# A change to a kernel

A Trainium2 kernel in raw Bass. Each change is traced through the code before it is run; then its result is given, and at the end why.

## The inputs

From the reference program:

~~~python
kernel_name = 'mk_vit_tower_cls_d2_tok_img1024_r4_f848ba'
~~~

The reference program's inputs, by name, type and shape:

~~~text
x: float32 [16, 3, 96, 96]
cls_tok: float32 [1, 1, 256]
L0_tok_W: float32 [256, 768]
L0_tok_b: float32 [256]
L0_tok_cls_token: float32 [1, 1, 256]
L0_tok_pos_embed: float32 [1, 37, 256]
L0_attn_Wq: float32 [256, 256]
L0_attn_Wk: float32 [256, 256]
L0_attn_Wv: float32 [256, 256]
L0_attn_Wo: float32 [256, 256]
L0_attn_lambda_q1: float32 [16]
L0_attn_lambda_k1: float32 [16]
L0_attn_lambda_q2: float32 [16]
L0_attn_lambda_k2: float32 [16]
L0_attn_ln_w: float32 [32]
L0_attn_ln_b: float32 [32]
L0_ffn_weight: float32 [256, 256]
L0_ffn_disha: float32 [64, 256]
L1_attn_q_proj: float32 [256, 256]
L1_attn_k_proj: float32 [256, 256]
L1_attn_v_proj: float32 [256, 256]
L1_attn_o_proj: float32 [256, 256]
L1_ffn_W_router: float32 [256, 4]
L1_ffn_W1: float32 [4, 256, 1024]
L1_ffn_b1: float32 [4, 1024]
L1_ffn_Wo: float32 [1024, 256]
L1_ffn_bo: float32 [256]
L1_ffn_ln_gamma: float32 [256]
L1_ffn_ln_beta: float32 [256]
~~~

## The kernel

This version passes the check below. Parts that the changes do not touch are left out, as marked.

~~~python
from contextlib import ExitStack
import math
import numpy as np
import concourse.bass as bass
from concourse import mybir
F32 = mybir.dt.float32
F32R = mybir.dt.float32r
BF16 = mybir.dt.bfloat16
ALU = mybir.AluOpType
ACT = mybir.ActivationFunctionType
AX = mybir.AxisListType.X
P = 128
B, CIN, IMG, PATCH = 16, 3, 96, 16
NP = IMG // PATCH
PD = CIN * PATCH * PATCH
S = NP * NP + 2
E = 256
EC = E // P
PC = PD // P
G = 2
GB = B // G
TT = 102
GT = 3
GN = GT * TT
NT = G * GT
N = G * GN
H0, D0 = 8, 16
H1, D1 = 16, 16
HC = H1 // EC
KT = 3
KC = -(-H1 // KT)
KR = KT * S
VW = D1 + 1
NX = 4
FF = 1024
FC = FF // P
PAIRS = B // 2
HALF = 64
LAMBDA_INIT = 0.8 - 0.6 * math.exp(-0.3 * 12)
RMS_EPS, LN_EPS, LN_EPS_OUT = 1e-8, 1e-5, 1e-12
SCALE0 = 1.0 / D0 ** 0.25
SCALE1 = 1.0 / D1 ** 0.5
MASKED = -1e30
NORMS = 5
NV = 4
ROWS = 3 + NP * NP + 1
PAIR_EARLY = {NT: 0, NT + 1: 1}
KEYS_EARLY = {(NT - 1, 0): (0, (0, 1, 2)), (NT - 1, 1): (0, (3, 4, 5)), (NT - 1, 2): (0, (6, 7)),
              (NT - 1, 3): (1, (0, 1, 2)), (NT - 1, 4): (1, (3, 4, 5, 6, 7))}
QK_LATE = {0: (0, 1), 1: (2, 3)}
KEYS_LATE = {1: 0, 2: 1}
def route_steps(slot):
    return [(i, slot - 2 * i) for i in reversed(range(GT)) if 0 <= slot - 2 * i < 4]
def pair_routes(p, half):
    return route_steps(2 * (p - PAIRS // G) + half) if p >= PAIRS // G else []
def tower_kernel(nc, patches, tok_w, rows, sel, wqkv, rope, lam, lnwb, wo0, wf, disha, wq1, wk1, wv1,
                 wo1, hmask, vmask, vones, causal, rowsel, ident_in, wr, w1, b1, low, wo2, tail, out):
    with ExitStack() as ctx:
        def sb(name, shape, dt=F32):
            return ctx.enter_context(nc.sbuf_tensor(name, shape, dt))
        def sem(name):
            return ctx.enter_context(nc.semaphore(name))
        bank = [ctx.enter_context(nc.psum_tensor(f"bank{i}", [P, 512], F32)) for i in range(8)]
# ... lines 64 to 81 left out
        low_sb = sb("low_sb", [2 * NX, 2])
        wo2_sb = sb("wo2_sb", [P, FC, E])
        tail_sb = sb("tail_sb", [P, 3 * E + NX])
        bo_sb = tail_sb[:, 0:E]
# ... lines 86 to 102 left out
        lnwb_s = sb("lnwb_s", [P, 2])
        pool_b = sb("pool_b", [P, FC * N])
        hT = pool_b[:, :].rearrange("p (c n) -> p c n", c=FC)
        patches_sb = pool_b[:, 0:PC * N].rearrange("p (t c n) -> p t c n", t=NT, c=PC)
        ms = sb("ms", [P, 2, 2, H0])
# ... lines 108 to 120 left out
        def sb_early(name, shape, dt=F32):
            return early.enter_context(nc.sbuf_tensor(name, shape, dt))
# ... lines 123 to 194 left out
        ot_done, ot_copied = sem("ot_done"), sem("ot_copied")
        logit_done, oh_ready, ohb_done = sem("logit_done"), sem("oh_ready"), sem("ohb_done")
        xm_ready, ohT_copied = sem("xm_ready"), sem("ohT_copied")
        w_hi_ready, w_lo_ready, b1_ready = sem("w_hi_ready"), sem("w_lo_ready"), sem("b1_ready")
        x3_split = sem("x3_split")
        ff_done, ff_ready, y_done = sem("ff_done"), sem("ff_ready"), sem("y_done")
        xbo_ready, hb_ready, yo_ready, y_taken = sem("xbo_ready"), sem("hb_ready"), sem("yo_ready"), sem("y_taken")
        def tile_cols(t):
            return slice(t * TT, (t + 1) * TT)
        def pair_cols(p, i):
            b = 2 * p + i
            at = (b // GB) * GN + (b % GB) * S
            return slice(at, at + S)
# ... lines 208 to 236 left out
        def _(pe):
            mm = nc.tensor.matmul
            def turn(k, t, src, psum, rows_=TT):
                for c in range(EC):
                    last = nc.tensor.transpose(psum[:, c * P:c * P + rows_], src[0:rows_, c * P:(c + 1) * P],
                                               ident[0:rows_, 0:rows_])
                last.then_inc(turned[k], 1)
            def project(t):
                pe.wait_ge(d_patch[t], 16)
                if t:
                    pe.wait_ge(h_ready, t)
                for c in range(PC):
                    mm(bank[2][0:TT, 0:E], patches_sb[:, t, c, :], tok_w_sb[:, c, :],
                       start=(c == 0), stop=False)
                mm(bank[2][0:TT, 0:E], sel_sb[:, tile_cols(t)], rows_sb[:, :],
                   start=False, stop=True).then_inc(proj_done, 1)
# ... lines 253 to 280 left out
            def to_ffn(t):
                pe.wait_ge(xn_ready[1], t + 1)
                turn(2, t, xn[:, t, :], bank[5])
                pe.wait_ge(copied[2], t + 1)
                pe.wait_ge(wo_added, t + 1)
                for c in range(EC):
                    last = mm(bank[3][0:TT, 0:E], xTf[:, c, :], wf_sb[:, c, :], start=(c == 0), stop=(c == EC - 1))
                last.then_inc(ffn_done, 1)
            def to_second(t):
                pe.wait_ge(xn_ready[2], t + 1)
                if t:
                    pe.wait_ge(copied[3], t)
                turn(3, t, xn[:, t, :], bank[6])
            def qk_unit(g, i, o):
                w, c_out = (wq1_sb, i) if i < EC else (wk1_sb, i - EC)
                if g and i == 0:
                    pe.wait_ge(copied[3], NT)
                if g and i >= EC:
                    pe.wait_ge(qk1_copied, EC + i + 1)
                for c in range(EC):
                    last = mm(o[:, 0:GN], w[:, c, c_out * P:(c_out + 1) * P],
                              x1T[:, c, g * GN:(g + 1) * GN], start=(c == 0), stop=(c == EC - 1))
                last.then_inc(qk1_done, 1)
            def values(p):
                pe.wait_ge(x3_ready, p + 1)
                if p:
                    pe.wait_ge(v1_copied, p)
                for i in range(2):
                    for c in range(EC):
                        last = mm(bank[7][0:KR, i * E:(i + 1) * E],
                                  x3[:, p % 2, i, c, :, :].rearrange("p j k -> p (j k)"), wv1_sb[:, c, :],
                                  start=(c == 0), stop=(c == EC - 1))
                last.then_inc(v1_done, 1)
            def scores(p):
                g = 2 * p // GB
                pe.wait_ge(qk1_copied, 2 * EC * (g + 1))
                if p:
                    pe.wait_ge(s1_sub, p)
                for c in range(EC):
                    o = bank[c][:, 0:HC * S]
                    mm(o, rowsel_sb[:, :], causal_sb[:, :].unsqueeze(1).to_broadcast([S, HC, S]),
                       start=True, stop=False, skip_group_check=True)
                    for i in range(2):
                        b = (2 * p + i) % GB
                        last = mm(bank[c][HALF * i:HALF * i + S, 0:HC * S], qT[:, g, c, b * S:(b + 1) * S],
                                  km[g][:, c, b, :, :], start=False, stop=(i == 1), skip_group_check=True)
                last.then_inc(s1_done, 1)
            def turn_probs(p):
                pe.wait_ge(p1_ready, p + 1)
                if p:
                    pe.wait_ge(pv_copied, p)
                else:
                    pe.wait_ge(ffn_added, NT)
                pf = prob[:, p % 2, :, :, :].rearrange("p c h k -> p (c h k)")
                for c in range(KC):
                    r = KR if c < KC - 1 else S
                    last = nc.tensor.transpose(bank[2 + c // 4][0:r, (c % 4) * P:(c % 4 + 1) * P],
                                               pf[:, c * KR:c * KR + r], ident[:, :])
                last.then_inc(pt_done, 1)
            def mix_values(p):
                pe.wait_ge(pt_copied_a, p + 1)
                pe.wait_ge(pt_copied_v, p + 1)
                pe.wait_ge(v1_copied, p + 1)
                for c in range(KC):
                    r, w = (KR, KT * VW) if c < KC - 1 else (S, VW)
                    at = (c % 4) * 2 * KT * VW
                    o = bank[2 + c // 4][0:HALF + S, at:at + 2 * KT * VW].rearrange("p (i w) -> p i w", i=2)
                    last = mm(o[:, :, 0:w], pT[0:r, p % 2, c, 0:HALF + S],
                              vb[0:r, p % 2, c, :, :, :].rearrange("p i j w -> p i (j w)")[:, :, 0:w],
                              start=True, stop=True)
                last.then_inc(pv_done, 1)
            def turn_mixed(p):
                pe.wait_ge(on_ready, p + 1)
                if p:
                    pe.wait_ge(ot_copied, p)
                for c in range(EC):
                    last = nc.tensor.transpose(bank[4][:, c * P:(c + 1) * P], on[:, p % 2, c * P:(c + 1) * P],
                                               ident[:, :])
                last.then_inc(ot_done, 1)
            def route(t, step_):
                if step_ == 0:
                    if t % GT == 0:
                        pe.wait_ge(ot_copied, (t // GT + 1) * PAIRS // G)
                        pe.wait_ge(qk1_copied, 2 * EC * G)
                    if t:
                        pe.wait_ge(copied[4], t)
                    for c in range(EC):
                        last = mm(bank[5][0:TT, 0:E], aT1[:, c, tile_cols(t)], wo1_sb[:, c, :],
                                  start=(c == 0), stop=(c == EC - 1))
                    last.then_inc(wo1_done, 1)
                elif step_ == 1:
                    pe.wait_ge(xn_ready[3], t + 1)
                    turn(4, t, xn[:, t, :], bank[5])
                elif step_ == 2:
                    pe.wait_ge(copied[4], t + 1)
                    if t:
                        pe.wait_ge(xm_ready, t)
                        pe.wait_ge(ohT_copied, t)
                    for c in range(EC):
                        last = mm(bank[6][0:TT, 0:NX], x3T[:, c, tile_cols(t)], wr_sb[:, c, :],
                                  start=(c == 0), stop=(c == EC - 1))
                    last.then_inc(logit_done, 1)
                else:
                    pe.wait_ge(oh_ready, t + 1)
                    for e in range(NX):
                        mm(bank[6][:, e * TT:(e + 1) * TT], oh[0:TT, t % 2, 0, e:e + 1].to_broadcast([TT, P]),
                           identb[0:TT, 0:TT], start=True, stop=True)
                    mm(bank[6][0:2 * NX, NX * TT:NX * TT + TT],
                       oh[0:TT, t % 2, :, :].rearrange("p a x -> p (a x)"), identb[0:TT, 0:TT],
                       start=True, stop=True).then_inc(ohb_done, 1)
            for s_, n in ((d_tok, 16), (d_rows, 16), (d_sel, 16)):
                pe.wait_ge(s_, n)
            project(0)
            project(1)
            pe.wait_ge(d_id, 16)
            pe.wait_ge(d_qkv, 16)
            for t in range(-1, NT + 2):
                if t in PAIR_EARLY:
                    scores(PAIR_EARLY[t])
                    values(PAIR_EARLY[t])
                if 1 <= t <= NT:
                    to_wo(t - 1)
                if t >= 2:
                    to_second(t - 2)
                if t == NT - 1:
                    pe.wait_ge(qkv_copied, 2 * NT)
                    qk_unit(0, EC + 1, bank[4])
                    qk_unit(0, 1, bank[0])
                if t + 1 < NT:
                    to_qkv(t + 1)
                if 2 <= t + 2 < NT:
                    project(t + 2)
                if 1 <= t <= NT:
                    to_ffn(t - 1)
                if t == NT - 2:
                    pe.wait_ge(d_l1, 16 * 8)
                    pe.wait_ge(copied[3], GT)
                    qk_unit(0, EC, bank[7])
                    qk_unit(0, 0, bank[2])
            for p in range(PAIRS):
                ahead = 1 <= p < PAIRS - 1
                if ahead:
                    scores(p + 1)
                turn_probs(p)
                if ahead:
                    values(p + 1)
                for i in QK_LATE.get(p, ()):
                    qk_unit(1, i, bank[5 + i % 2])
                if p:
                    turn_mixed(p - 1)
                for i, step_ in pair_routes(p, 0):
                    route(i, step_)
                mix_values(p)
                for i, step_ in pair_routes(p, 1):
                    route(i, step_)
            turn_mixed(PAIRS - 1)
            pe.wait_ge(d_w1, 32)
            def experts(g, f):
                n = g * FC + f
                cols = slice(g * GN, (g + 1) * GN)
                if f == 0:
                    pe.wait_ge(xm_ready, GT * (g + 1))
                    pe.wait_ge(ohT_copied, GT * (g + 1))
                if n >= 2:
                    pe.wait_ge(ff_ready, n - 1)
                if n == 0:
                    pe.wait_ge(b1_ready, 1)
                o = bank[n % 2][:, 0:GN]
                mm(o, b1_parts[:, f * P:(f + 1) * P], ohT[:, cols], start=True, stop=False)
                for w, x in ((w_hi, xm_hi), (w_hi, xm_lo), (w_lo, xm_hi)):
                    if w is w_hi:
                        pe.wait_ge(w_hi_ready, n + 1)
                    else:
                        pe.wait_ge(w_lo_ready, n + 1)
                    for e in range(NX):
                        for c in range(EC):
                            last = mm(o, w[:, n % 2, c * NX + e, :], x[:, c, e, cols], start=False,
                                      stop=(w is w_lo and e == NX - 1 and c == EC - 1))
                last.then_inc(ff_done, 1)
            def down(t):
                pe.wait_ge(ff_ready, FC * (t // GT + 1))
                if t >= 2:
                    pe.wait_ge(y_taken, t - 1)
                for f in range(FC):
                    last = mm(bank[2 + t % 2][0:TT, 0:E], hT[:, f, tile_cols(t)], wo2_sb[:, f, :],
                              start=(f == 0), stop=(f == FC - 1))
                last.then_inc(y_done, 1)
            for f in range(FC):
                experts(0, f)
                for i, step_ in route_steps(f):
                    route(GT + i, step_)
            for f in range(FC):
                experts(1, f)
                if f % 2 and f // 2 < GT:
                    down(f // 2)
            for t in range(GT, NT):
                down(t)
        @block.scalar
        def _(act):
            fn = nc.scalar.activation
            def turn_out(k, t, psum, dst, **affine):
                act.wait_ge(turned[k], t + 1)
                fn(dst, psum[:, 0:EC * P].rearrange("p (c n) -> p c n", c=EC)[:, :, 0:TT],
                   ACT.Identity if affine else ACT.Copy, **affine).then_inc(copied[k], 1)
            def h_copy(t):
                act.wait_ge(proj_done, t + 1)
                fn(h[0:TT, t, :], bank[2][0:TT, 0:E], ACT.Copy).then_inc(h_ready, 1)
            def qkv_out(t):
                act.wait_ge(qkv_done, t + 1)
                if t >= 1:
                    act.wait_ge(rope_ready, t)
                if t >= 2:
                    act.wait_ge(prodv_ready, t - 1)
                    act.wait_ge(att_ready, t - 1)
                fn(qk[0:TT, :], bank[0][0:TT, :], ACT.Copy).then_inc(qkv_copied, 1)
                fn(v0[0:TT, t % 2, :], bank[1][0:TT, 0:E], ACT.Copy).then_inc(qkv_copied, 1)
            def exps(t):
                act.wait_ge(s0_ready, t + 1)
                fn(s0[0:TT], s0[0:TT], ACT.Exp, scale=SCALE0).then_inc(p0_ready, 1)
            def squares(t):
                act.wait_ge(att_ready, t + 1)
                fn(attsq[0:TT, :], att[0:TT, :], ACT.Square).then_inc(sq_ready, 1)
            def queries_out(g, c, psum, n):
                act.wait_ge(qk1_done, n)
                fn(qT[:, g, c, :], psum[:, 0:GN], ACT.Copy).then_inc(qk1_copied, 1)
            def keys_out(g, c, psum, n, heads=range(HC)):
                act.wait_ge(qk1_done, n)
                src = psum[:, 0:GB * S].rearrange("p (b k) -> p b k", b=GB)
                for j in heads:
                    last = fn(km[g][:, c, :, j, :], src, ACT.Copy, scale=hmask_sb[:, j:j + 1])
                if HC - 1 in heads:
                    last.then_inc(qk1_copied, 1)
            def keys_late(c, heads):
                keys_out(1, c, bank[5 + c], 3 * EC + c + 1, heads)
            def keys_early(t, place):
                if (t, place) in KEYS_EARLY:
                    c, heads = KEYS_EARLY[t, place]
                    keys_out(0, c, bank[(7, 4)[c]], (1, 3)[c], heads)
            def probs(p):
                act.wait_ge(s1_sub, p + 1)
                x = prob[:, p % 2, :, :, :]
                fn(x, x, ACT.Exp, scale=SCALE1).then_inc(p1_ready, 1)
            def probs_out(p):
                act.wait_ge(pt_done, p + 1)
                if p >= 2:
                    act.wait_ge(pv_done, p - 1)
                fn(pT[:, p % 2, 0:4, :], bank[2][0:KR, :].rearrange("p (c n) -> p c n", c=4),
                   ACT.Copy).then_inc(pt_copied_a, 1)
            def mixed_out(p):
                act.wait_ge(pv_done, p + 1)
                if p >= 2:
                    act.wait_ge(on_ready, p - 1)
                for i in range(2):
                    rows_ = slice(HALF * i, HALF * i + S)
                    o = bank[2][rows_, 0:8 * KT * VW].rearrange("p (c i w) -> p c i w", c=4, i=2)
                    fn(oc[rows_, p % 2, 0:4 * KT, :].rearrange("p (c j) w -> p c (j w)", c=4), o[:, :, i, :], ACT.Copy)
                    at = i * KT * VW
                    fn(oc[rows_, p % 2, 4 * KT:5 * KT, :].rearrange("p j w -> p (j w)"),
                       bank[3][rows_, at:at + KT * VW], ACT.Copy)
                    at += 2 * KT * VW
                    last = fn(oc[rows_, p % 2, 5 * KT, :], bank[3][rows_, at:at + VW], ACT.Copy)
                last.then_inc(pv_copied, 1)
            def mixed_turned(p):
                act.wait_ge(ot_done, p + 1)
                at = pair_cols(p, 0).start
                fn(aT1[:, :, at:at + 2 * S].rearrange("p c (i n) -> p c i n", i=2),
                   bank[4][:, 0:EC * P].rearrange("p (c i n) -> p c i n", c=EC, i=2)[:, :, :, 0:S],
                   ACT.Copy).then_inc(ot_copied, 1)
            def route(t, step_):
                if step_ == 1:
                    turn_out(4, t, bank[5], x3T[:, :, tile_cols(t)])
                elif step_ == 3:
                    act.wait_ge(xm_ready, t + 1)
                    fn(ohT[:, tile_cols(t)], bank[6][0:2 * NX, NX * TT:NX * TT + TT], ACT.Copy).then_inc(ohT_copied, 1)
            def weights_up(n):
                if n >= 2:
                    act.wait_ge(ff_done, n - 1)
                f = n % FC
                fn(w_hi[:, n % 2, :, :], w1_sb[:, :, :, f * P:(f + 1) * P].rearrange("p c x n -> p (c x) n"),
                   ACT.Copy).then_inc(w_hi_ready, 1)
            h_copy(0)
            h_copy(1)
            for t in range(-1, NT + 2):
                if 1 <= t <= NT:
                    if t == 1:
                        act.wait_ge(dve_setup, 1)
                    turn_out(1, t - 1, bank[5], aT[:, :, :], scale=lnwb_s[:, 0:1], bias=lnwb_s[:, 1:2])
                keys_early(t, 0)
                if 0 <= t < NT:
                    exps(t)
                keys_early(t, 1)
                if t >= 2:
                    turn_out(3, t - 2, bank[6], x1T[:, :, tile_cols(t - 2)])
                keys_early(t, 2)
                if t in PAIR_EARLY:
                    probs(PAIR_EARLY[t])
                if t + 1 < NT:
                    turn_out(0, t + 1, bank[4], xT0[:, :, :])
                    qkv_out(t + 1)
                if t == -1:
                    act.wait_ge(s_lam, 1)
                    fn(lam_e[:, :], lam_e[:, :], ACT.Exp).then_inc(s_lame, 1)
                if 0 <= t < NT:
                    squares(t)
                keys_early(t, 3)
                if 2 <= t + 2 < NT:
                    h_copy(t + 2)
                if 1 <= t <= NT:
                    turn_out(2, t - 1, bank[5], xTf[:, :, :])
                keys_early(t, 4)
                if t == NT - 2:
                    queries_out(0, 0, bank[2], 2)
                elif t == NT - 1:
                    queries_out(0, 1, bank[0], 2 * EC)
            for p in range(PAIRS):
                probs_out(p)
                if 1 <= p < PAIRS - 1:
                    probs(p + 1)
                elif p:
                    act.wait_ge(d_w1, 32)
                    weights_up(0)
                for i in range(EC if p == 0 else 0):
                    queries_out(1, i, bank[5 + i], 2 * EC + i + 1)
                if p in KEYS_LATE:
                    keys_late(KEYS_LATE[p], range(HC // 2))
                if p:
                    mixed_turned(p - 1)
                for i, step_ in pair_routes(p, 0):
                    route(i, step_)
                mixed_out(p)
                if p in KEYS_LATE:
                    keys_late(KEYS_LATE[p], range(HC // 2, HC))
                for i, step_ in pair_routes(p, 1):
                    route(i, step_)
            mixed_turned(PAIRS - 1)
            def experts(g, f):
                n = g * FC + f
                act.wait_ge(ff_done, n + 1)
                fn(hT[:, f, g * GN:(g + 1) * GN], bank[n % 2][:, 0:GN], ACT.Gelu).then_inc(ff_ready, 1)
            for f in range(FC):
                weights_up(f + 1)
                experts(0, f)
                for i, step_ in route_steps(f):
                    route(GT + i, step_)
            for f in range(FC):
                if f + 1 < FC:
                    weights_up(FC + f + 1)
                experts(1, f)
        @block.vector
        def _(dve):
            tt, ts, red = nc.vector.tensor_tensor, nc.vector.tensor_scalar, nc.vector.tensor_reduce
            count = [0]
            r = slice(0, TT)
            def mark(ins):
                count[0] += 1
                ins.then_inc(s_v, 1)
                return count[0]
            def need(n):
                dve.wait_ge(s_v, n)
            def step(ins):
                need(mark(ins))
            def moments_1(k, t, src):
                return mark(nc.vector.bn_stats(stats[r, k, t, :], src))
            def moments_2(k, t, n):
                need(n)
                return mark(nc.vector.bn_aggr(mean[r, k, t, :], stats[r, k, t, :]))
            def moments_3(k, t, n, eps):
                need(n)
                ts(vare[r, k, t, :], mean[r, k, t, 1:2], eps, None, ALU.add).then_inc(var_ready[k], 1)
            def moments(k, t, src, eps):
                moments_3(k, t, moments_2(k, t, moments_1(k, t, src)), eps)
            def normed(k, t, src, dst):
                dve.wait_ge(rstd_ready[k], t + 1)
                ts(dst, src, mean[r, k, t, 0:1], rstd[r, k, t, :], ALU.subtract, ALU.mult).then_inc(xn_ready[k], 1)
            def prepare():
                dve.wait_ge(d_small, 16 * 7)
                step(tt(lam_p[:], lam_sb[:, :, 0, :], lam_sb[:, :, 1, :], ALU.mult))
                red(lam_e[:, :], lam_p[:], AX, ALU.add).then_inc(s_lam, 1)
                step(ts(lnwb_s[:, :], lnwb_sb[:, :], 1.0 - LAMBDA_INIT, None, ALU.mult))
                dve.wait_ge(s_lame, 1)
                step(tt(neg_lam[:], lam_e[:, 1:2], lam_e[:, 0:1], ALU.subtract))
                step(ts(neg_lam[:], neg_lam[:], -LAMBDA_INIT, None, ALU.add))
                nc.vector.memset(oc[:], 1.0).then_inc(dve_setup, 1)
            def halves(x):
                return x.rearrange("p (n a d) -> p n a d", n=H0, a=2)
            q, k_ = halves(qk_c[r, 0:E]), halves(qk_c[r, E:2 * E])
            av = att[r, :].rearrange("p (n e) -> p n e", n=H0)
            mx, sm, rc = (small[r, i] for i in range(3))
            def added(k, t, done, psum, gone):
                dve.wait_ge(done, t + 1)
                tt(h[r, t, :], h[r, t, :], psum[r, 0:E], ALU.add).then_inc(gone, 1)
                dve.wait_ge(gone, t + 1)
                moments(k, t, h[r, t, :], LN_EPS)
            def softmax_in(p):
                dve.wait_ge(s1_done, p + 1)
                if p >= 2:
                    dve.wait_ge(pt_done, p - 1)
                for c in range(EC):
                    sc = bank[c][:, 0:HC * S].rearrange("p (h k) -> p h k", h=HC)
                    m = smx[:, p % 2, c, :]
                    step(red(m, sc, AX, ALU.max))
                    last = tt(prob[:, p % 2, c], sc, m.unsqueeze(2).to_broadcast([P, HC, S]), ALU.subtract)
                last.then_inc(s1_sub, 1)
            def values(p):
                dve.wait_ge(v1_done, p + 1)
                if p >= 2:
                    dve.wait_ge(pv_done, p - 1)
                nf = KC - 1
                for i in range(2):
                    src = bank[7][0:KR, i * E:i * E + nf * KT * D1].rearrange("p (c j e) -> p c j e", c=nf, j=KT)
                    tt(vb[:, p % 2, 0:nf, i, :, 0:D1], src, vmask_sb[:, :, :].unsqueeze(1).to_broadcast([KR, nf, KT, D1]),
                       ALU.mult)
                    last = nc.vector.tensor_copy(vb[0:S, p % 2, nf, i, 0, 0:D1],
                                                 bank[7][0:S, i * E + nf * KT * D1:(i + 1) * E])
                last.then_inc(v1_copied, 1)
# ... lines 696 to 754 left out
                       .to_broadcast([TT, NV, 2 * D0, H0]), ALU.mult).then_inc(prodv_mine, 1)
                if before:
                    dve.wait_ge(wo_done, t)
                    tt(h[r, t - 1, :], h[r, t - 1, :], bank[3][r, 0:E], ALU.add).then_inc(wo_added, 1)
                if here:
                    dve.wait_ge(prodv_mine, t + 1)
                    red(av[:, 0:NV, :], prodv[r, 0:NV], AX, ALU.add)
                if before:
                    dve.wait_ge(wo_added, t)
                    moments(1, t - 1, h[r, t - 1, :], LN_EPS)
                if here:
                    dve.wait_ge(prodv_ready, t + 1)
                    red(av[:, NV:H0, :], prodv[r, NV:H0], AX, ALU.add).then_inc(att_ready, 1)
                if before:
                    normed(1, t - 1, h[r, t - 1, :], xn[r, t - 1, :])
                if after:
                    dve.wait_ge(qkv_copied, 2 * t + 4)
                    cos = rope_sb[r, t + 1, 0, :].unsqueeze(1).to_broadcast([TT, 4 * H0, D0])
                    turned_c = mark(tt(qk_c[r, :].rearrange("p (g d) -> p g d", d=D0),
                                       qk[r, :].rearrange("p (g d) -> p g d", d=D0), cos, ALU.mult))
                if here:
                    dve.wait_ge(sq_ready, t + 1)
                    step(red(ms[r, t % 2, 0, :], attsq[r, :].rearrange("p (n e) -> p n e", n=H0), AX, ALU.add))
                    ts(ms[r, t % 2, 0, :], ms[r, t % 2, 0, :], 1.0 / (2 * D0), RMS_EPS,
                       ALU.mult, ALU.add).then_inc(ms_ready, 1)
                if after:
                    need(turned_c)
                    dve.wait_ge(rope_s_ready, t + 2)
                    tt(qk_c[r, :], qk_c[r, :], qk_s[r, :], ALU.add).then_inc(rope_ready, 1)
                if after:
                    dve.wait_ge(rope_ready, t + 2)
            def probs_out(p):
                dve.wait_ge(pt_done, p + 1)
                nc.vector.tensor_copy(pT[:, p % 2, 4, :], bank[3][0:KR, 0:P])
                nc.vector.tensor_copy(pT[0:S, p % 2, 5, :], bank[3][0:S, P:2 * P]).then_inc(pt_copied_v, 1)
            def mixed(p):
                dve.wait_ge(pv_copied, p + 1)
                if p >= 2:
                    dve.wait_ge(ot_done, p - 1)
                if p:
                    dve.wait_ge(on_ready, p)
                step(nc.vector.reciprocal(orc[:, :], oc[:, p % 2, :, D1]))
                tt(on[:, p % 2, :].rearrange("p (h e) -> p h e", h=H1), oc[:, p % 2, :, 0:D1],
                   orc[:, :].unsqueeze(2).to_broadcast([P, H1, D1]), ALU.mult).then_inc(on_ready, 1)
            def route(t, step_):
                if step_ == 0:
                    added(3, t, wo1_done, bank[5], wo1_added)
                elif step_ == 1:
                    normed(3, t, h[r, t, :], xn[r, t, :])
                elif step_ == 2:
                    dve.wait_ge(logit_done, t + 1)
                    step(red(lmax[r, :], bank[6][r, 0:NX], AX, ALU.max))
                    step(nc.vector.scalar_tensor_tensor(out=lcand[r, :], in0=bank[6][r, 0:NX], scalar=lmax[r, :],
                                                        in1=tie_sb[r, :], op0=ALU.is_equal, op1=ALU.mult))
                    step(red(lmax[r, :], lcand[r, :], AX, ALU.max))
                    ts(oh[r, t % 2, 0, :], lcand[r, :], lmax[r, :], None, ALU.is_equal)
                    ts(oh[r, t % 2, 1, :], lcand[r, :], lmax[r, :], None, ALU.is_equal).then_inc(oh_ready, 1)
                    dve.wait_ge(oh_ready, t + 1)
                else:
                    dve.wait_ge(ohb_done, t + 1)
                    dve.wait_ge(x3_split, t + 1)
                    for x, src in ((xm_hi, x3_hi[:].bitcast(F32)), (xm_lo, x3_lo)):
                        for c in range(EC):
                            last = tt(x[:, c, :, tile_cols(t)],
                                      bank[6][:, 0:NX * TT].rearrange("p (x n) -> p x n", x=NX),
                                      src[:, t % 2, c, :].unsqueeze(1).to_broadcast([P, NX, TT]), ALU.mult)
                    last.then_inc(xm_ready, 1)
            def bias_parts():
                step(nc.vector.tensor_copy(b1_parts[:, :], b1_sb[:, :]))
                step(ts(b1_sb[:, :], b1_sb[:, :], low_sb[:, 0:1], None, ALU.mult))
                nc.vector.scalar_tensor_tensor(out=b1_parts[:, :], in0=b1_parts[:, :].bitcast(F32),
                                               scalar=low_sb[:, 1:2], in1=b1_sb[:, :],
                                               op0=ALU.mult, op1=ALU.add).then_inc(b1_ready, 1)
            def weights_low(n):
                dve.wait_ge(w_hi_ready, n + 1)
                f = n % FC
                tt(w_lo[:, n % 2, :, :], w1_sb[:, :, :, f * P:(f + 1) * P].rearrange("p c x n -> p (c x) n"),
                   w_hi[:, n % 2, :, :].bitcast(F32), ALU.subtract).then_inc(w_lo_ready, 1)
            dve.wait_ge(d_rope, 16)
            attend(-1)
            prepare()
            for t in range(NT + 2):
                attend(t)
            for p in range(PAIRS):
                ahead = 1 <= p < PAIRS - 1
                if ahead:
                    softmax_in(p + 1)
                if p == PAIRS // G:
                    dve.wait_ge(d_tail, 16)
                probs_out(p)
                if ahead:
                    values(p + 1)
                elif p:
                    weights_low(0)
                for i, step_ in pair_routes(p, 0):
                    route(i, step_)
                for i, step_ in pair_routes(p, 1):
                    if step_ == 1:
                        route(i, step_)
                mixed(p)
                if p == 2:
                    bias_parts()
                for i, step_ in pair_routes(p, 1):
                    if step_ == 3:
                        route(i, step_)
            def finish(t):
                dve.wait_ge(y_done, t + 1)
                dve.wait_ge(xbo_ready, t + 1)
                tt(y[r, t % 2, :], bank[2 + t % 2][r, 0:E], xbo[r, t % 2, :], ALU.add).then_inc(y_taken, 1)
                dve.wait_ge(y_taken, t + 1)
                moments(4, t, y[r, t % 2, :], LN_EPS_OUT)
                normed(4, t, y[r, t % 2, :], y[r, t % 2, :])
                dve.wait_ge(xn_ready[4], t + 1)
                step(tt(y[r, t % 2, :], y[r, t % 2, :], gamma_sb[r, :], ALU.mult))
                dve.wait_ge(hb_ready, t + 1)
                if t >= 2:
                    dve.wait_ge(d_out[t % 2], 16 * (t // 2))
                tt(yo[r, t % 2, :], y[r, t % 2, :], hb[r, t % 2, :], ALU.add).then_inc(yo_ready, 1)
                dve.wait_ge(yo_ready, t + 1)
            for f in range(FC):
                weights_low(f + 1)
                for i, step_ in route_steps(f):
                    route(GT + i, step_)
            for f in range(FC):
                if f + 1 < FC:
                    weights_low(FC + f + 1)
                if f % 2 == 0 and 2 <= f and f // 2 - 1 < GT:
                    finish(f // 2 - 1)
            for t in range(GT, NT):
                finish(t)
        @block.gpsimd
        def _(pool):
            tt = nc.gpsimd.tensor_tensor
            r = slice(0, TT)
            nc.gpsimd.memset(expo[:, :], -0.5).then_inc(s_p, 1)
            for g in range(G):
                nc.gpsimd.memset(aT1[:, :, g * GN + GB * S:(g + 1) * GN], 0.0)
            pool.wait_ge(d_id, 16)
            nc.gpsimd.tensor_copy(identb[:, :], ident[:, :])
            pool.wait_ge(d_small, 16 * 7)
            nc.gpsimd.tensor_copy(causal_sb[:, :], causal_f[:, :])
            nc.gpsimd.tensor_copy(rowsel_sb[:, :], rowsel_f[:, :])
            pool.wait_ge(d_w0, 32)
            tt(wf_sb[:], wf_sb[:], disha_sb[:, :].unsqueeze(1).to_broadcast([P, EC, E]), ALU.add).then_inc(s_setup, 1)
            pool.wait_ge(s_p, 1)
            def power(k, t):
                pool.wait_ge(var_ready[k], t + 1)
                tt(rstd[r, k, t, :], vare[r, k, t, :], expo[r, 0:1], ALU.pow).then_inc(rstd_ready[k], 1)
            q = qk_c[r, 0:E].rearrange("p (n a d) -> p n a d", n=H0, a=2)
            k_ = qk_c[r, E:2 * E].rearrange("p (n a d) -> p n a d", n=H0, a=2)
            def products(t):
                pool.wait_ge(rope_ready, t + 1)
                tt(prod[r, 1], q[:, :, 1, :].unsqueeze(2).to_broadcast([TT, H0, H0, D0]),
                   k_[:, :, 1, :].unsqueeze(1).to_broadcast([TT, H0, H0, D0]), ALU.mult).then_inc(prod1_ready, 1)
            def value_products(t):
                pool.wait_ge(amix_ready, t + 1)
                nv = H0 - NV
                tt(prodv[r, NV:H0], amix[r, NV:H0].unsqueeze(2).to_broadcast([TT, nv, 2 * D0, H0]),
                   v0[r, t % 2, :].rearrange("p (m e) -> p e m", m=H0).unsqueeze(1).to_broadcast([TT, nv, 2 * D0, H0]),
                   ALU.mult).then_inc(prodv_ready, 1)
            def rotary(t):
                pool.wait_ge(qkv_copied, 2 * t + 1)
                if t == 0:
                    pool.wait_ge(d_rope, 16)
                else:
                    pool.wait_ge(rope_ready, t)
                half = D0 // 2
                x = qk[r, :].rearrange("p (g a d) -> p g a d", a=2, d=half)
                xs = qk_s[r, :].rearrange("p (g a d) -> p g a d", a=2, d=half)
                for a in range(2):
                    sin = rope_sb[r, t, 1, a * half:(a + 1) * half].unsqueeze(1).to_broadcast([TT, 4 * H0, half])
                    last = tt(xs[:, :, a, :], x[:, :, 1 - a, :], sin, ALU.mult)
                last.then_inc(rope_s_ready, 1)
            def rms_power(t):
                pool.wait_ge(ms_ready, t + 1)
                tt(ms[r, t % 2, 1, :], ms[r, t % 2, 0, :], expo[r, 0:H0], ALU.pow).then_inc(rms_ready, 1)
            def repeat(p):
                if p % (PAIRS // G) == 0:
                    pool.wait_ge(copied[3], GT * (2 * p // PAIRS + 1))
                if p >= 2:
                    pool.wait_ge(v1_done, p - 1)
                for i in range(2):
                    for c in range(EC):
                        last = nc.gpsimd.tensor_copy(
                            x3[:, p % 2, i, c],
                            x1T[:, c, pair_cols(p, i)].unsqueeze(1).to_broadcast([P, KT, S]))
                last.then_inc(x3_ready, 1)
            def route(t, step_):
                if step_ == 0:
                    power(3, t)
                elif step_ == 1:
                    pool.wait_ge(copied[4], t + 1)
                    if t >= 2:
                        pool.wait_ge(xm_ready, t - 1)
                    nc.gpsimd.tensor_copy(x3_hi[:, t % 2], x3T[:, :, tile_cols(t)]).then_inc(s_p, 1)
                    pool.wait_ge(s_p, t + 2)
                    tt(x3_lo[:, t % 2], x3T[:, :, tile_cols(t)], x3_hi[:, t % 2].bitcast(F32),
                       ALU.subtract).then_inc(x3_split, 1)
            for t in range(-1, NT + 2):
                here, before, after = 0 <= t < NT, 1 <= t <= NT, t + 1 < NT
                if here:
                    products(t)
                if after:
                    power(0, t + 1)
                if t >= 2:
                    power(2, t - 2)
                if here:
                    value_products(t)
                if before:
                    power(1, t - 1)
                if after:
                    rotary(t + 1)
                if here:
                    rms_power(t)
                if t in (NT - 2, NT - 1):
                    repeat(t - (NT - 2))
            for p in range(PAIRS):
                if p + 2 < PAIRS:
                    repeat(p + 2)
                for half in range(2):
                    for i, step_ in pair_routes(p, half):
                        route(i, step_)
            pool.wait_ge(d_tail, 16)
            def residual(t):
                pool.wait_ge(xn_ready[3], t + 1)
                if t >= 2:
                    pool.wait_ge(yo_ready, t - 1)
                tt(xbo[r, t % 2, :], xn[r, t, :], bo_sb[r, :], ALU.add).then_inc(xbo_ready, 1)
                tt(hb[r, t % 2, :], h[r, t, :], beta_sb[r, :], ALU.add).then_inc(hb_ready, 1)
            for f in range(FC):
                for i, step_ in route_steps(f):
                    route(GT + i, step_)
            residual(0)
            residual(1)
            for t in range(NT):
                power(4, t)
                if t + 2 < NT:
                    residual(t + 2)
def rope_tables():
    inv = (1.0 / np.float32(10000.0) ** (np.arange(0, D0, 2, dtype=np.float32) / np.float32(D0))).astype(np.float32)
    slot = np.arange(N) % GN
    pos = (slot % S).astype(np.float32)
    f = pos[:, None] * inv[None, :]
    cos, sin = np.cos(f), np.sin(f)
    t = np.stack([np.concatenate([cos, cos], 1), np.concatenate([-sin, sin], 1)], 1).astype(np.float32)
    return np.ascontiguousarray(t.reshape(NT, TT, 2, D0).transpose(1, 0, 2, 3))
def kernel(x, cls_tok, L0_tok_W, L0_tok_b, L0_tok_cls_token, L0_tok_pos_embed, L0_attn_Wq, L0_attn_Wk,
           L0_attn_Wv, L0_attn_Wo, L0_attn_lambda_q1, L0_attn_lambda_k1, L0_attn_lambda_q2,
           L0_attn_lambda_k2, L0_attn_ln_w, L0_attn_ln_b, L0_ffn_weight, L0_ffn_disha, L1_attn_q_proj,
           L1_attn_k_proj, L1_attn_v_proj, L1_attn_o_proj, L1_ffn_W_router, L1_ffn_W1, L1_ffn_b1,
           L1_ffn_Wo, L1_ffn_bo, L1_ffn_ln_gamma, L1_ffn_ln_beta):
    from concourse import bacc
    from concourse.bass_utils import run_bass_kernel_spmd
    a = np.asarray
    def chunks(w):
        w = a(w)
        return np.ascontiguousarray(w.reshape(w.shape[0] // P, P, w.shape[1]).transpose(1, 0, 2))
    def tiled(v, reps):
        return np.concatenate([a(v)] * reps, axis=0)
    pt = a(x).reshape(B, CIN, NP, PATCH, NP, PATCH).transpose(0, 2, 4, 1, 3, 5).reshape(B, NP * NP, PD)
    slots = np.zeros((G, GN, PD), np.float32)
    for b in range(B):
        at = (b % GB) * S
        slots[b // GB, at + 2:at + S] = pt[b]
    patches = np.ascontiguousarray(slots.reshape(NT, TT, PC, P).transpose(3, 0, 2, 1))
    sel = np.zeros((ROWS, N), np.float32)
    for g in range(G):
        for n in range(GB * S):
            s = n % S
            for row in ([0], [1, 3], [2, 3 + s - 1])[min(s, 2)]:
                sel[row, g * GN + n] = 1.0
    rows = np.concatenate([a(cls_tok).reshape(1, E), a(L0_tok_cls_token).reshape(1, E),
                           a(L0_tok_b).reshape(1, E), a(L0_tok_pos_embed).reshape(S - 1, E)], 0)
    order = np.arange(E).reshape(2 * H0, D0 // 2, 2).transpose(0, 2, 1).reshape(E)
    wqkv = chunks(np.concatenate([a(L0_attn_Wq)[:, order], a(L0_attn_Wk)[:, order], a(L0_attn_Wv)], 1))
    lam = np.stack([a(L0_attn_lambda_q1), a(L0_attn_lambda_k1), a(L0_attn_lambda_q2), a(L0_attn_lambda_k2)])
    lam = np.ascontiguousarray(np.broadcast_to(lam.reshape(1, 2, 2, D0), (P, 2, 2, D0)))
    lnwb = np.stack([tiled(L0_attn_ln_w, P // (2 * D0)), tiled(L0_attn_ln_b, P // (2 * D0))], 1)
    part = np.arange(P)
    hmask = (part[:, None] // D1 == np.arange(HC)[None, :]).astype(np.float32)
    vmask = np.zeros((KR, KT, D1), np.float32)
    vones = np.zeros((KR, 2, KC, 2, KT, VW), np.float32)
    for j in range(KT):
        vmask[j * S:(j + 1) * S, j] = 1.0
        vones[j * S:(j + 1) * S, :, :, :, j, D1] = 1.0
    causal = np.where(np.tril(np.ones((S, S), bool)), 0.0, MASKED).astype(np.float32)
    rowsel = (part[None, :] % HALF == np.arange(S)[:, None]).astype(np.float32)
    w1 = np.ascontiguousarray(a(L1_ffn_W1).reshape(NX, EC, P, FF).transpose(2, 1, 0, 3))
    low = np.array([[0.0, 1.0]] * NX + [[1.0, -1.0]] * NX, np.float32)
    tie = np.arange(NX, 0, -1).astype(np.float32)
# ... lines 1045 to 1057 left out
    for name, v in arrays.items():
        v = np.ascontiguousarray(v)
        named[f"in_{name}"] = v
        args.append(nc.dram_tensor(f"in_{name}", v.shape, mybir.dt.from_np(v.dtype), kind="ExternalInput").ap())
    args.append(nc.dram_tensor("out_0", (N, E), F32, kind="ExternalOutput").ap())
# ... lines 1063 to 1067 left out
~~~

## The check

Each version is built for the chip and then run in the instruction-level simulator with its race detector on. The run must end, and the outputs must be finite and agree with the reference within bounds. A version can fail by a data race, a semaphore race, a deadlock, NaN or inf, wrong values, a read of memory that it has not written, or a refusal by the build. The simulator fills memory that was never written with NaN and refuses most reads of bytes that still belong to an earlier tile.

## Change 1, to the kernel above

~~~diff
--- before.py
+++ after.py
@@ -421,6 +421,8 @@
                 ahead = 1 <= p < PAIRS - 1
                 if ahead:
                     scores(p + 1)
+                for i, step_ in pair_routes(p - 1, 1):
+                    route(i, step_)
                 turn_probs(p)
                 if ahead:
                     values(p + 1)
@@ -431,9 +433,10 @@
                 for i, step_ in pair_routes(p, 0):
                     route(i, step_)
                 mix_values(p)
-                for i, step_ in pair_routes(p, 1):
-                    route(i, step_)
             turn_mixed(PAIRS - 1)
+            for i, step_ in pair_routes(PAIRS - 1, 1):
+                route(i, step_)
+            route(GT, 0)
             pe.wait_ge(d_w1, 32)
             def experts(g, f):
                 n = g * FC + f
@@ -467,7 +470,7 @@
                 last.then_inc(y_done, 1)
             for f in range(FC):
                 experts(0, f)
-                for i, step_ in route_steps(f):
+                for i, step_ in route_steps(f + 1):
                     route(GT + i, step_)
             for f in range(FC):
                 experts(1, f)
@@ -550,7 +553,7 @@
                 if step_ == 1:
                     turn_out(4, t, bank[5], x3T[:, :, tile_cols(t)])
                 elif step_ == 3:
-                    act.wait_ge(xm_ready, t + 1)
+                    act.wait_ge(ohb_done, t + 1)
                     fn(ohT[:, tile_cols(t)], bank[6][0:2 * NX, NX * TT:NX * TT + TT], ACT.Copy).then_inc(ohT_copied, 1)
             def weights_up(n):
                 if n >= 2:
@@ -593,6 +596,8 @@
                 elif t == NT - 1:
                     queries_out(0, 1, bank[0], 2 * EC)
             for p in range(PAIRS):
+                for i, step_ in pair_routes(p - 1, 1):
+                    route(i, step_)
                 probs_out(p)
                 if 1 <= p < PAIRS - 1:
                     probs(p + 1)
@@ -610,9 +615,9 @@
                 mixed_out(p)
                 if p in KEYS_LATE:
                     keys_late(KEYS_LATE[p], range(HC // 2, HC))
-                for i, step_ in pair_routes(p, 1):
-                    route(i, step_)
             mixed_turned(PAIRS - 1)
+            for i, step_ in pair_routes(PAIRS - 1, 1):
+                route(i, step_)
             def experts(g, f):
                 n = g * FC + f
                 act.wait_ge(ff_done, n + 1)
@@ -620,7 +625,7 @@
             for f in range(FC):
                 weights_up(f + 1)
                 experts(0, f)
-                for i, step_ in route_steps(f):
+                for i, step_ in route_steps(f + 1):
                     route(GT + i, step_)
             for f in range(FC):
                 if f + 1 < FC:
@@ -811,7 +816,7 @@
                     ts(oh[r, t % 2, 1, :], lcand[r, :], lmax[r, :], None, ALU.is_equal).then_inc(oh_ready, 1)
                     dve.wait_ge(oh_ready, t + 1)
                 else:
-                    dve.wait_ge(ohb_done, t + 1)
+                    dve.wait_ge(ohT_copied, t + 1)
                     dve.wait_ge(x3_split, t + 1)
                     for x, src in ((xm_hi, x3_hi[:].bitcast(F32)), (xm_lo, x3_lo)):
                         for c in range(EC):
@@ -846,6 +851,9 @@
                     values(p + 1)
                 elif p:
                     weights_low(0)
+                for i, step_ in pair_routes(p - 1, 1):
+                    if step_ == 3:
+                        route(i, step_)
                 for i, step_ in pair_routes(p, 0):
                     route(i, step_)
                 for i, step_ in pair_routes(p, 1):
@@ -854,9 +862,9 @@
                 mixed(p)
                 if p == 2:
                     bias_parts()
-                for i, step_ in pair_routes(p, 1):
-                    if step_ == 3:
-                        route(i, step_)
+            for i, step_ in pair_routes(PAIRS - 1, 1):
+                route(i, step_)
+            route(GT, 0)
             def finish(t):
                 dve.wait_ge(y_done, t + 1)
                 dve.wait_ge(xbo_ready, t + 1)
@@ -873,7 +881,7 @@
                 dve.wait_ge(yo_ready, t + 1)
             for f in range(FC):
                 weights_low(f + 1)
-                for i, step_ in route_steps(f):
+                for i, step_ in route_steps(f + 1):
                     route(GT + i, step_)
             for f in range(FC):
                 if f + 1 < FC:
@@ -981,8 +989,8 @@
                     pool.wait_ge(yo_ready, t - 1)
                 tt(xbo[r, t % 2, :], xn[r, t, :], bo_sb[r, :], ALU.add).then_inc(xbo_ready, 1)
                 tt(hb[r, t % 2, :], h[r, t, :], beta_sb[r, :], ALU.add).then_inc(hb_ready, 1)
-            for f in range(FC):
-                for i, step_ in route_steps(f):
+            for slot in range(FC + 1):
+                for i, step_ in route_steps(slot):
                     route(GT + i, step_)
             residual(0)
             residual(1)
~~~

### Trace

**Step 1. The hunks in order.**
- PE pair loop: `pair_routes(p - 1, 1)` goes between `scores(p + 1)` and `turn_probs(p)`; the odd slot after `mix_values(p)` goes. Banks 5 and 6.
- PE after the loop: odd slot of pair 7, then `route(GT, 0)` (bank 5, `aT1`, `wo1_done`).
- PE experts: `route_steps(f + 1)`.
- ACT step 3: waits on `ohb_done` instead of `xm_ready` (bank 6, `ohT`).
- ACT pair loop: odd slot of p-1 at the head, that of pair 7 after `mixed_turned(7)`; experts use `f + 1`.
- DVE step 3: waits on `ohT_copied` instead of `ohb_done`.
- DVE pair loop: step 3 of slot p-1 goes before the even slot; the tail gets the pair 7 slot and `route(GT, 0)`; experts use `f + 1`.
- Pool: `slot in range(FC + 1)`.

**Step 2. The slots.** `route_steps` gives 0:(0,0); 1:(0,1); 2:(1,0),(0,2); 3:(1,1),(0,3); 4:(2,0),(1,2); 5:(2,1),(1,3); 6:(2,2); 7:(2,3); 8: none. Pairs 4 to 7 carry slots 0 to 7. At p=0, `pair_routes(-1, 1)` is empty because -1 < 4. With `f + 1` the experts cover slots 1 to 8, and `route(GT, 0)` supplies slot 0 on PE and DVE. ACT has no step 0. Pool runs slots 0 to 8. Each engine does every (t, step) once, so the increments match.

**Step 3. Does DVE lose a normed or a step 3?** `if step_ == 1` still runs in pair p for slots 1, 3, 5. Step 3 of slots 3 and 5 runs at p=6 and p=7. The tail runs `pair_routes(7, 1)` = (2,3), which has no step 1 to duplicate. Nothing is lost.

**Step 4. Bank 6 in step 3.** PE writes columns 0 to 407 and 408 to 509, then `ohb_done` = t+1. ACT waits for it, copies to `ohT`, then increments `ohT_copied`. DVE waits `ohT_copied` t+1 and only then reads. The Trainium skill's PSUM page makes even two readers of one bank and quadrant collide; here ACT's completion gates DVE. DVE's lost `ohb_done` wait is covered through ACT, which waited on it. The next PE write, step 2 of t+1, waits `xm_ready` and `ohT_copied` >= t+1, both readers. PE step 3 of the same t overwrites the logits after `oh_ready` t+1, which follows DVE's reads.

**Step 5. Is there now a cycle?** The old chain was PE, DVE, ACT; the new one is PE, ACT, DVE. ACT step 3 no longer needs DVE. DVE step 3 needs ACT, so ACT must get there without anything later from DVE.

Pair 5: PE does scores(6) (`s1_sub` 6 from DVE p=4), then route(0,1), needing `xn_ready[3]` 1 from DVE p=4. ACT opens with turn_out, giving `copied[4]`=1. PE goes on to turn_probs(5), values(6), turn_mixed(4), (1,0) with `copied[4]`>=1, (0,2), mix_values(5). DVE does softmax_in(6), probs_out(5), values(6), added(1), logits(0), normed(1), mixed(5). Pool, blocked at (0,1), is released by that `copied[4]`=1; it then does repeat(7) (`v1_done`>=6, from pair 4) and power(3,1).

Pair 6: PE scores(7) needs `s1_sub` 7, DVE p=5. PE (1,1) needs `xn_ready[3]` 2, DVE p=5. PE (0,3) needs `oh_ready` 1, DVE p=5. ACT opens with (1,1), then (0,3) on `ohb_done` 1. DVE reaches (0,3) after values(7), with `ohT_copied` 1 and Pool's `x3_split` 1 available. PE (1,2) waits `xm_ready` 1, and DVE issues that before (1,2). values(7) needs `x3_ready` 8, already reached by Pool at p=5.

Pair 7: (2,1) and (1,3) need `xn_ready[3]` 3 and `oh_ready` 2, both DVE p=6. DVE's weights_low(0) needs `w_hi_ready` 1; ACT issues weights_up(0) after probs_out(7), which PE's turn_probs(7) feeds. PE (2,2) needs `xm_ready` 2, from DVE (1,3) after that. No cycle.

**Step 6. The seam.** PE: turn_mixed(7) on `on_ready` 8 (DVE mixed(7)); route(2,3) on `oh_ready` 3; route(3,0) on `ot_copied` >= (3//3+1)*8//2 = 8, `qk1_copied` 8, `copied[4]` 3. ACT: mixed_turned(7) gives `ot_copied` 8, then (2,3) on `ohb_done` 3. DVE: (2,3) on `ohT_copied` 3 and `x3_split` 3, then added(3) on `wo1_done` 4. PE does not need `xm_ready` 3 until experts(0,0). All of it advances.

Is `aT1` complete for tile 3? It covers columns 306 to 407, images of group 1, and `ot_copied` 8 covers every pair. Bank 5's last user is turn_out of t=2, which `copied[4]` >= 3 closes.

**Step 7. Experts.** f=0: PE experts(0,0), then (3,1) on `xn_ready[3]` 4. DVE weights_low(1) needs `w_hi_ready` 2 from ACT weights_up(1), issued before ACT's expert wait; DVE then does normed(3) after Pool's power(3,3). ACT copies after experts(0,0). f=1: ACT weights_up(2) waits `ff_done` 1; DVE follows. PE does (4,0) and (3,2), with `xm_ready` 3 already posted. f=2: PE (4,1),(3,3); ACT in the same order; DVE (3,3) on `ohT_copied` 4, by an ACT that waits only for `ff_done` 3 and PE. PE experts(0,3) needs `w_lo_ready` 4, which DVE issues at the head of f=2. Last: slot 7, (5,3), at f=6; slot 8 is empty. experts(1,0) asks for `xm_ready` 6 and `ohT_copied` 6, both reached.

**Step 8. Two-slot buffers.** Can `oh[t % 2]` be overwritten while PE still reads it? DVE step 3 of t-2 precedes step 2 of t, and its `ohT_copied` wait implies `ohb_done` t-1. For `x3_hi` and `x3_lo`, Pool waits `xm_ready` t-1 for t>=2; at t=3 that is 2, after DVE (1,3). `xm_hi`, `xm_lo`, `ohT` and `x3T` are written by tile columns, disjoint from group 0 columns that experts read. Pool's `s_p` target t+2 keeps its order of increments.

**Step 9. Operands and unseen lines.** No new operand or engine kind appears. Allocations and DMA waits are left out (partly left out: attend, kernel, to_qkv, to_wo); `wo1_sb` was already read after `d_l1`, so the earlier read of it, still after that wait, brings no new overwrite. Bank 0 at experts(0,0) still follows softmax_in(7) through `xm_ready` 3.

**Step 10. Weighing.** No place traced stays open. The riskiest new access is DVE's read of bank 6 beside ACT's `ohT` copy, closed by `dve.wait_ge(ohT_copied, t + 1)`; next is the early `route(GT, 0)`, closed by its `ot_copied` wait of 8. The forecast is a pass.

Verdict before the run: it passes the check (chance of passing: 92 in 100).

### Result

The version passed the check.

## Why change 1 passed

A near version failed with a data race:

~~~text
PsumBankConflict: PSUM bank conflict (core 0): DVE READ(bank6) and the earlier Activation READ(bank6) both use PSUM bank 6, partitions 0-31, and nothing orders them: the earlier instruction is Activation instruction #148 and engine DVE is only synchronized with Activation instructions through #146.
Prior Instruction I-1517 : ACT Activation wait:S[ohb_done]>=1 out=[dt.float32r@ohT_set:[[612, 8], [1, 102]]] in=[dt.float32@bank6_set+408:[[512, 8], [1, 102]], 0, 1, 0] func=ActivationFunctionType.Copy  update:S[ohT_copied]++1
[cut]
~~~

From that version to this one:

~~~diff
--- before.py
+++ after.py
@@ -817,5 +817,5 @@
                     dve.wait_ge(oh_ready, t + 1)
                 else:
-                    dve.wait_ge(ohb_done, t + 1)
+                    dve.wait_ge(ohT_copied, t + 1)
                     dve.wait_ge(x3_split, t + 1)
                     for x, src in ((xm_hi, x3_hi[:].bitcast(F32)), (xm_lo, x3_lo)):
~~~

The weak place is PSUM bank 6 in step 3. PE writes it and posts `ohb_done`. ACT then copies columns from 408 on, partitions 0-7, into `ohT`, and DVE reads columns 0 to 407 on all partitions for `xm_hi` and `xm_lo`. The change lets ACT start at `act.wait_ge(ohb_done, t + 1)`, where it used to wait for `xm_ready`, so ACT no longer runs after DVE. What orders the two readers now is `dve.wait_ge(ohT_copied, t + 1)`: the copy itself posts that increment.

The near version kept `dve.wait_ge(ohb_done, t + 1)` on DVE. Both engines then left on the same increment. The message names exactly that pair: the ACT Copy with `wait:S[ohb_done]>=1` reading `bank6_set+408`, and a DVE read of bank 6, partitions 0-31. The columns differ, but the deciding rule, from the message and the PSUM page, is per bank and 32-partition quadrant, reads against reads included.

The reversed order closes no cycle: ACT's step 3 needs only `ohb_done`, and PE's next step 2 still waits for both `xm_ready` and `ohT_copied`.

On a chip. No chip run of this version is shown, and a pass in the simulator leaves that open.

The trace in hindsight. The forecast was right. Step 4 decided it: it saw that two readers of one bank and quadrant collide and named the `ohT_copied` wait that orders them.

Step 7's count holds when recounted: `weights_low(f + 1)` at f=2 is n=3 and posts `w_lo_ready` 4, which PE experts(0,3) needs.

Step 9 rested partly on left-out lines, the allocations and DMA waits. The result settles, for the checker, the doubts over deadlock and over those lines.

To carry over. When a change turns a serial hand-off between readers of one PSUM bank into waits on a shared producer, check that one reader still waits for the other's completion, even where their columns are disjoint.
